# A change to a kernel

A Trainium2 kernel in Tile for eight cores. Each change is traced through the code before it is run; then its result is given, and at the end why.

## The inputs

From the reference program:

~~~python
kernel_name = 'mk_flamingo_gated_d1_seqx_r2_b094e6'
~~~

The reference program's inputs, by name, type and shape, before any split over the cores:

~~~text
x: bfloat16 [2, 1024, 2048]
ctx_4096: bfloat16 [2, 2048, 2048]
g_xattn: bfloat16 [1]
g_ffn: bfloat16 [1]
L0_xattn_x1_scale: bfloat16 [1]
L0_xattn_x1_zp: bfloat16 [1]
L0_xattn_x2_scale: bfloat16 [1]
L0_xattn_x2_zp: bfloat16 [1]
L0_ffn_W_up: bfloat16 [2048, 2048]
L0_ffn_gate_w: bfloat16 [4, 2048]
L0_ffn_expert_bias: bfloat16 [4]
L0_ffn_lora_A: bfloat16 [4, 8, 2048]
L0_ffn_lora_B: bfloat16 [4, 2048, 8]
~~~

## The kernel

This version passes the check below.

~~~python
from contextlib import ExitStack
import concourse.bass as bass
import concourse.tile as tile
from concourse import mybir
from concourse.libnrt import (
    PhysicalAddress,
    get_dma_mask_from_physical,
    logical_to_physical_core_id,
)
F32 = mybir.dt.float32
F16 = mybir.dt.float16
BF = mybir.dt.bfloat16
ALU = mybir.AluOpType
ACTF = mybir.ActivationFunctionType
ENG = mybir.EngineType
GROUPS = [list(range(8))]
P = 128
D = 2048
ARMS = 512
SHIFT = 1024.0
def input_shard_spec():
    return {
        "x": ("core_a", ("core_b", "hbm"), None),
        "ctx_4096": ("core_a", None, None),
    }
def _core(arm, rank):
    lg = arm.logical - arm.logical % 8 + rank
    ph = logical_to_physical_core_id(lg, arm.node_id_4, trn_type="TRN2")
    return ph, PhysicalAddress.from_phys(ph, node_id=arm.node_id_4)
def _bits(m):
    return bin(m).count("1")
def kernel(tc: tile.TileContext, ins: dict, outs: list) -> None:
    nc = tc.nc
    V, A, G, T, S = nc.vector, nc.scalar, nc.gpsimd, nc.tensor, nc.sync
    out = outs[0]
    x_in = ins["x"].rearrange("b (t p) d -> p (b t) d", p=P)
    c_in = ins["ctx_4096"].rearrange("b (i p) d -> p (b i) d", p=P)
    out_v = out.rearrange("b (r t p) o -> p (b r) t o", t=2, p=P)
    with ExitStack() as es:
        es.enter_context(
            tc.manual_schedule(engines={ENG.PE, ENG.DVE, ENG.Activation, ENG.Pool, ENG.SP})
        )
        const = es.enter_context(tc.tile_pool(name="const", bufs=1))
        work = es.enter_context(tc.tile_pool(name="work", bufs=1))
        psA = es.enter_context(tc.tile_pool(name="psA", bufs=4, space=bass.MemoryType.PSUM))
        psB = es.enter_context(tc.tile_pool(name="psB", bufs=4, space=bass.MemoryType.PSUM))
        sh = es.enter_context(tc.tile_pool(name="sh", bufs=1))
        stage = es.enter_context(tc.tile_pool(name="stage", bufs=1))
        K4 = 4096
        WARM = 32
        wpool = es.enter_context(tc.tile_pool(name="wt", bufs=1))
        def pa(shape, dt):
            return psA.tile(shape, dt, tag="pa", name="pa")
        def pb(shape, dt):
            return psB.tile(shape, dt, tag="pb", name="pb")
        sc2 = const.tile([P, 2], BF, name="sc2")
        sc1 = const.tile([P, 2], BF, name="sc1")
        scg = const.tile([P, 2], BF, name="scg")
        eb = const.tile([P, 4], BF, name="eb")
        q2ctx = ExitStack()
        q2pool = q2ctx.enter_context(tc.tile_pool(name="q2", bufs=1))
        cx = [q2pool.tile([P, D], BF, name=f"c{k}") for k in range(16)]
        cq = [c[:].bitcast(F16) for c in cx]
        xt = [sh.tile([P, D], BF, name=f"x{t}", offset=(4 + t) * K4) for t in range(2)]
        a_nat = const.tile([P, D], BF, name="a_nat")
        lb_nat = const.tile([P, 4, P], BF, name="lb_nat")
        def scalar_load(tile_, k, n):
            G.dma_start(out=tile_[:, k : k + 1], in_=ins[n][:].partition_broadcast(P))
        scalar_load(sc1, 0, "L0_xattn_x1_scale")
        scalar_load(sc1, 1, "L0_xattn_x1_zp")
        scalar_load(sc2, 0, "L0_xattn_x2_scale")
        scalar_load(sc2, 1, "L0_xattn_x2_zp")
        eps, junk1 = const.tile([P, 1], F32, name="eps"), const.tile([P, 1], F32, name="junk1")
        warm = const.tile([P, P], BF, name="warm")
        V.memset(eps[:], 1e-5)
        A.activation(junk1[:], eps[:], ACTF.Sqrt)
        for n in range(4):
            S.dma_start(out=xt[0][:, n * 512 : n * 512 + 512], in_=x_in[:, 0, n * 512 : n * 512 + 512])
        for n in range(2):
            S.dma_start(out=xt[1][:, n * 1024 : n * 1024 + 1024], in_=x_in[:, 1, n * 1024 : n * 1024 + 1024])
        S.dma_start(out=a_nat[0:32, :], in_=ins["L0_ffn_lora_A"].rearrange("e r h -> (e r) h"))
        S.dma_start(out=a_nat[32:36, :], in_=ins["L0_ffn_gate_w"][:, :])
        for n in range(2):
            S.dma_start(out=cx[0][:, n * 1024 : n * 1024 + 1024], in_=c_in[:, 0, n * 1024 : n * 1024 + 1024])
        for k in (1, 2, 3):
            S.dma_start(out=cx[k][:], in_=c_in[:, k, :])
        for k, n in enumerate(("g_xattn", "g_ffn")):
            S.dma_start(out=scg[:, k : k + 1], in_=ins[n][:].partition_broadcast(P))
        for k in (4, 5, 6):
            S.dma_start(out=cx[k][:], in_=c_in[:, k, :])
        idb = const.tile([P, P], BF, name="idb")
        idh = const.tile([P, P], F16, name="idh")
        for idt in (idb, idh):
            G.memset(idt[:], 0.0)
            G.affine_select(
                out=idt[:], in_=idt[:], compare_op=ALU.not_equal, fill=1.0, base=0,
                pattern=[[-1, P]], channel_multiplier=1,
            )
        lbT = const.tile([P, 512], BF, name="lbT")
        zm = [const.tile([P, P], BF, name=f"zm{t}") for t in range(2)]
        inv = const.tile([P, 2], F32, name="inv")
        zz = const.tile([P, 2], F32, name="zz")
        nz1 = const.tile([P, 1], F32, name="nz1")
        nz2 = const.tile([P, 1], F32, name="nz2")
        th = const.tile([P, 2], F32, name="th")
        cs = const.tile([P, 1], F32, name="cs")
        cxs = const.tile([P, 1], F32, name="cxs")
        czz = const.tile([P, 1], F32, name="czz")
        cfs = th[:, 1:2]
        qx = [stage.tile([P, D], F16, name=f"qx{t}") for t in range(2)]
        q1T = work.tile([P, 16, 2 * P], F16, name="q1T")
        xp = [sh.tile([P, D], F32, name="xp0", offset=0), work.tile([P, D], F32, name="xp1")]
        wtm = [wpool.tile([P, 16, P], BF, name=f"wtm{p}") for p in range(2)]
        wta = [wpool.tile([P, 8, 16 * P], BF, name=f"wta{p}") for p in range(2)]
        AT = const.tile([P, 16, 36], BF, name="AT")
        ccA = ExitStack()
        def send_w():
            G.tensor_tensor(hold[:], wtm[0][:, 15, 0:1], wtm[1][:, 15, 0:1], ALU.add)
            cc = ccA.enter_context(
                tc.collective(replica_groups=GROUPS, sems=10, shared_outs=[w[:] for w in wta])
            )
            for arm in tc.SwitchCoreId([ENG.Pool], n=ARMS):
                me = arm.logical % 8
                def end(p, slot, d, sem):
                    _, at = _core(arm, me ^ d)
                    return bass.Dst(wta[p][:, slot, :], rid=at.rid, pnc=at.pnc, write_sem=sem.sem)
                cross = get_dma_mask_from_physical(arm.pa.phys, _core(arm, me ^ 4)[0])
                assert _bits(cross) == 8
                def send(transfers):
                    cc.remote_dma_fused(
                        [bass.RemoteDMATransfer(dma_engine_mask=m, srcs=[src], dsts=dsts) for m, src, dsts in transfers]
                    )
                def own(p):
                    near, far = cc.sems[5 * p : 5 * p + 2]
                    src = wtm[p][:].rearrange("p a b -> p (a b)")
                    to_near = [end(p, me, d, near) for d in (0, 1, 2)]
                    to_far = (cross, src, [end(p, me, 4, far)])
                    send([(0xFFFF, src, to_near)])
                    send([to_far])
                def relay_far(p):
                    far, pair, die = cc.sems[5 * p + 1 : 5 * p + 4]
                    cc.wait_inc(far, 8, acquire=[wta[p][:, me ^ 4, :]])
                    send([(0xFFFF, wta[p][:, me ^ 4, :], [end(p, me ^ 4, 1, pair), end(p, me ^ 4, 2, die)])])
                def relay_near(p):
                    near, _, pair = cc.sems[5 * p : 5 * p + 3]
                    cc.wait_inc(near, 48, acquire=[wta[p][:, me ^ d, :] for d in (0, 1, 2)])
                    send([(0xFFFF, wta[p][:, me ^ 2, :], [end(p, me ^ 2, 1, pair)])])
                    cc.wait_inc(pair, 32, acquire=[wta[p][:, me ^ d, :] for d in (3, 5)])
                def last(p):
                    die, pair2 = cc.sems[5 * p + 3 : 5 * p + 5]
                    cc.wait_inc(die, 16, acquire=[wta[p][:, me ^ 6, :]])
                    send([(0xFFFF, wta[p][:, me ^ 6, :], [end(p, me ^ 6, 1, pair2)])])
                    cc.wait_inc(pair2, 16, acquire=[wta[p][:, me ^ 7, :]])
                G.tensor_copy(hold[:], cx[14][:, 0:1])
                own(0)
                relay_far(0)
                relay_near(0)
                last(0)
                own(1)
                relay_far(1)
                relay_near(1)
                last(1)
        def quant_a(k, eng=V, sl=slice(0, D)):
            if eng is not A:
                eng.tensor_scalar(cq[k][:, sl], cx[k][:, sl], inv[:, 1:2], zz[:, 1:2], ALU.mult, ALU.add)
            else:
                A.activation(cq[k][:, sl], cx[k][:, sl], ACTF.Identity, bias=zz[:, 1:2], scale=inv[:, 1:2])
        halves = (slice(0, 1024), slice(1024, D))
        def quant_b(k, sl=slice(0, D), eng=V):
            eng.tensor_scalar(cq[k][:, sl], cq[k][:, sl], SHIFT, SHIFT + 255.0, ALU.max, ALU.min)
        def load_c(k):
            V.memset(cx[k][:, 0:2], 0.0)
            S.dma_start(out=cx[k][:], in_=c_in[:, k, :])
        def small(name, w=1):
            return const.tile([P, w], F32, name=name)
        sta = [const.tile([P, 4, 6], F32, name=f"sta{t}") for t in range(2)]
        stb = [const.tile([P, 4, 6], F32, name=f"stb{t}") for t in range(2)]
        def stat(st, src, n):
            V.bn_stats(st[:, n, :], src[:, n * 512 : (n + 1) * 512])
        def rstd(st, tag):
            mv, rs = small(f"mv{tag}", 2), small(f"rs{tag}")
            V.bn_aggr(mv[:], st[:].rearrange("p a b -> p (a b)"))
            sd = small(f"sd{tag}")
            A.activation(sd[:], mv[:, 1:2], ACTF.Sqrt, bias=eps[:])
            return mv, sd, rs
        def ln_coef(t):
            mv, sd, nm, a1, b1 = (small(f"{n}a{t}", w) for n, w in (("mv", 2), ("sd", 1), ("nm", 1), ("a1", 1), ("b1", 1)))
            V.bn_aggr(mv[:], sta[t][:].rearrange("p a b -> p (a b)"))
            A.activation(sd[:], mv[:, 1:2], ACTF.Sqrt, bias=epss[:], scale=ssq[:])
            V.tensor_scalar(nm[:], mv[:, 0:1], -1.0, None, ALU.mult)
            return sd, nm, a1, b1
        def ln_coef2(t, co, between):
            sd, nm, a1, b1 = co
            V.reciprocal(a1[:], sd[:])
            between()
            V.tensor_scalar(b1[:], nm[:], a1[:], zz[:, 0:1], ALU.mult, ALU.add)
        def ln_quant(t, co, lo, hi, step):
            a1, b1 = co[2:]
            sl = slice(lo * 512, hi * 512)
            if step == 0:
                V.tensor_scalar(qx[t][:, sl], xt[t][:, sl], a1[:], b1[:], ALU.mult, ALU.add)
            else:
                V.tensor_scalar(qx[t][:, sl], qx[t][:, sl], SHIFT, SHIFT + 255.0, ALU.max, ALU.min)
        def q_transpose(pt, t, lo, hi, at=0, evict=True):
            n = 4 * (hi - lo)
            for r in range(n):
                kc = 4 * lo + r
                T.transpose(pt[:, at + r, :], qx[t][:, kc * P : (kc + 1) * P], idh[:])
            if evict:
                evict_q(pt, t, lo, hi, at)
            return pt, t, lo, hi, at
        def evict_q(pt, t, lo, hi, at):
            A.activation(
                q1T[:, 4 * lo : 4 * hi, t * P : (t + 1) * P], pt[:, at : at + 4 * (hi - lo), :], ACTF.Identity, bias=nz1[:]
            )
        def x_prime_a(t):
            rsum = small(f"rsum{t}")
            A.activation(xp[t][:], qx[t][:], ACTF.Identity, bias=nz1[:], accum_out=rsum[:])
            return rsum
        def x_prime_b(t, rsum):
            nb = small(f"nb{t}")
            V.tensor_scalar(nb[:], rsum[:], czz[:], None, ALU.mult)
            return nb
        def x_prime_c(t, nb):
            A.activation(xp[t][:], xt[t][:], ACTF.Identity, bias=nb[:])
        accp = [pa, pb]
        acc = [[None] * 4, [None] * 4]
        def mm1(t, n, k):
            if k == 0:
                acc[t][n] = accp[t]([P, 512], F32)
            T.matmul(
                acc[t][n][:], q1T[:, k, t * P : (t + 1) * P], cq[k][:, n * 512 : (n + 1) * 512],
                start=(k == 0), stop=(k == 15),
            )
        def mm1_row(t, k):
            for n in range(4):
                mm1(t, n, k)
        hold = const.tile([P, 1], BF, name="hold")
        ssq, epss = small("ssq"), small("epss")
        wu = pb([P, 4, P], F32)
        def keep_warm(n):
            for k in range(n):
                T.matmul(wu[:, k % 4, :], warm[:], warm[:], start=True, stop=True)
        for n in range(3):
            stat(sta[0], xt[0], n)
            if n == 0:
                V.memset(warm[:], 0.0)
                keep_warm(WARM)
        G.tensor_tensor(ssq[:], sc1[:, 0:1], sc1[:, 0:1], ALU.mult)
        G.tensor_scalar(epss[:], ssq[:], 1e-5, None, ALU.mult)
        G.tensor_scalar(zz[:, 0:1], sc1[:, 1:2], SHIFT, None, ALU.add)
        G.tensor_scalar(nz1[:], zz[:, 0:1], -1.0, None, ALU.mult)
        stat(sta[0], xt[0], 3)
        co0 = ln_coef(0)
        V.reciprocal(inv[:, 1:2], sc2[:, 0:1])
        stat(sta[1], xt[1], 0)
        G.tensor_scalar(zz[:, 1:2], sc2[:, 1:2], SHIFT, None, ALU.add)
        ln_coef2(0, co0, lambda: None)
        quant_a(0, A, halves[0])
        quant_a(0, G, halves[1])
        G.tensor_tensor(cs[:], sc1[:, 0:1], sc2[:, 0:1], ALU.mult)
        G.tensor_scalar(nz2[:], zz[:, 1:2], -1.0, None, ALU.mult)
        wts = const.tile([P, 4], F32, name="wts")
        for e in range(4):
            G.memset(wts[:, e : e + 1], float(4 - e))
        def mm1_012(k):
            for n in range(3):
                mm1(1, n, k)
        def pq(n):
            return pb([P, n, P], F16)
        ln_quant(0, co0, 0, 1, 0)
        ln_quant(0, co0, 0, 1, 1)
        q_transpose(pq(4), 0, 0, 1)
        stat(sta[1], xt[1], 1)
        pt_ = pa([P, 16, 64], BF)
        for hc in range(16):
            T.transpose(pt_[:, hc, 0:36], a_nat[0:36, hc * P : (hc + 1) * P], idb[0:36, 0:36])
        A.copy(AT[:], pt_[:, :, 0:36])
        quant_b(0, halves[0])
        stat(sta[1], xt[1], 2)
        quant_b(0, halves[1])
        mm1_row(0, 0)
        keep_warm(1)
        quant_a(1, G, slice(768, D))
        quant_a(1, A, slice(0, 768))
        stat(sta[1], xt[1], 3)
        co1 = ln_coef(1)
        quant_b(1, slice(0, 768))
        ln_coef2(1, co1, lambda: quant_b(1, slice(768, D)))
        mm1_row(0, 1)
        quant_a(2, G, halves[1])
        quant_a(2, A, halves[0])
        ln_quant(1, co1, 0, 1, 0)
        quant_b(2, halves[0])
        ln_quant(1, co1, 0, 1, 1)
        q_transpose(pq(4), 1, 0, 1)
        mm1(0, 0, 2)
        mm1(0, 1, 2)
        quant_a(3, G)
        quant_b(2, halves[1])
        load_c(7)
        load_c(8)
        mm1(0, 2, 2)
        mm1(0, 3, 2)
        ln_quant(0, co0, 1, 4, 0)
        ln_quant(0, co0, 1, 4, 1)
        quant_b(3)
        A.activation(th[:], scg[:], ACTF.Tanh)
        A.activation(junk1[:], eps[:], ACTF.Sqrt)
        ptx = pq(8)
        for k in range(3):
            mm1_012(k)
        q_transpose(ptx, 0, 1, 3)
        ln_quant(1, co1, 1, 4, 0)
        ln_quant(1, co1, 1, 4, 1)
        mm1_row(0, 3)
        mm1_012(3)
        late = q_transpose(ptx, 1, 1, 2, evict=False)
        q_transpose(ptx, 0, 3, 4, 4)
        evict_q(*late)
        quant_a(4, G)
        quant_b(4)
        load_c(9)
        for arm in tc.SwitchCoreId([ENG.SP], n=ARMS):
            for p in range(2):
                r0 = p * 1024 + arm.logical % 8 * P
                S.dma_start_transpose(out=wtm[p][:], in_=ins["L0_ffn_W_up"][r0 : r0 + P, :])
        mm1_row(0, 4)
        quant_a(5)
        quant_b(5)
        load_c(10)
        mm1_row(0, 5)
        q_transpose(ptx, 1, 2, 4)
        mm1_012(4)
        mm1_012(5)
        for k in range(6):
            mm1(1, 3, k)
        rsum = [x_prime_a(t) for t in range(2)]
        LAST = 10
        on_pool = (6, 8, 10)
        for k in range(6, 17):
            if k < 16:
                if k == 14:
                    send_w()
                if k < 15:
                    quant_a(k, G if k in on_pool else A if k == 12 else V)
                else:
                    for sl in halves:
                        quant_a(k, V, sl)
                        quant_b(k, sl)
            if 6 < k < 15:
                quant_b(k - 1)
                if 9 < k + 4 < 16:
                    load_c(k + 4)
            if k == 14:
                quant_b(k)
            if k == 10:
                V.tensor_scalar(cxs[:], th[:, 0:1], cs[:], None, ALU.mult)
                V.tensor_scalar(czz[:], cxs[:], nz2[:], None, ALU.mult)
            if k == 11:
                nb = [x_prime_b(t, rsum[t]) for t in range(2)]
            if k == 13:
                x_prime_c(0, nb[0])
            if k == 15:
                x_prime_c(1, nb[1])
        for k in range(6, LAST):
            mm1_row(0, k)
            mm1_row(1, k)
        x1 = xp
        h = [q[:].bitcast(BF) for q in qx]
        hT = [sh.tile([P, 16, P], BF, name=f"hT{t}", offset=(2 + t) * K4) for t in range(2)]
        def evict1(t, n):
            sl = slice(n * 512, (n + 1) * 512)
            V.scalar_tensor_tensor(x1[t][:, sl], acc[t][n][:], cxs[:], xp[t][:, sl], ALU.mult, ALU.add)
            if n > 0:
                stat(stb[t], x1[t], n - 1)
            if n == 3:
                stat(stb[t], x1[t], 3)
        def ln2(t):
            mv, sd, rs = rstd(stb[t], f"b{t}")
            V.reciprocal(rs[:], sd[:])
            nm = small(f"nmb{t}")
            V.tensor_scalar(nm[:], mv[:, 0:1], rs[:], -1.0, ALU.mult, ALU.mult)
            for n in range(4):
                sl = slice(n * 512, (n + 1) * 512)
                if n % 2 == 0:
                    A.activation(h[t][:, sl], x1[t][:, sl], ACTF.Identity, bias=nm[:], scale=rs[:])
                else:
                    V.tensor_scalar(h[t][:, sl], x1[t][:, sl], rs[:], nm[:], ALU.mult, ALU.add)
        def h_transpose(t, half):
            pt = pa([P, 8, P], BF)
            for k in range(8):
                hc = 8 * half + k
                T.transpose(pt[:, k, :], h[t][:, hc * P : (hc + 1) * P], idb[:])
            dst = hT[t][:, 8 * half : 8 * half + 8, :]
            if half == 0:
                A.copy(dst[:, 0:4, :], pt[:, 0:4, :])
                A.copy(dst[:, 4:8, :], pt[:, 4:8, :])
            else:
                V.tensor_copy(dst, pt[:])
        zT = [const.tile([P, P], BF, name=f"zT{t}") for t in range(2)]
        def gate(t):
            pg = pa([P, 36], F32)
            for hc in range(16):
                T.matmul(pg[:], hT[t][:, hc, :], AT[:, hc, :], start=(hc == 0), stop=(hc == 15))
            lg, mx, wm, wx, oh = (
                small(f"lg{t}", 4), small(f"mx{t}"), small(f"wm{t}", 4), small(f"wx{t}"), small(f"oh{t}", 4)
            )
            V.tensor_tensor(lg[:], pg[:, 32:36], eb[:], ALU.add)
            V.tensor_reduce(mx[:], lg[:], mybir.AxisListType.X, ALU.max)
            V.scalar_tensor_tensor(wm[:], lg[:], mx[:], wts[:], ALU.is_equal, ALU.mult)
            V.tensor_reduce(wx[:], wm[:], mybir.AxisListType.X, ALU.max)
            V.tensor_scalar(oh[:], wm[:], wx[:], None, ALU.is_equal)
            V.tensor_tensor(
                zm[t][:].rearrange("p (j e r) -> p j e r", j=4, e=4),
                pg[:, 0:32].rearrange("p (e r) -> p e r", e=4).unsqueeze(1).broadcast_to([P, 4, 4, 8]),
                oh[:].unsqueeze(1).unsqueeze(3).broadcast_to([P, 4, 4, 8]),
                ALU.mult,
            )
        def z_transpose(t):
            pz = pa([P, P], BF)
            T.transpose(pz[:], zm[t][:], idb[:])
            A.copy(zT[t][:], pz[:])
        def lb_transpose():
            for o in range(1):
                V.transpose(
                    lbT[:].rearrange("q (p o) -> q o p", o=16),
                    lb_nat[:].rearrange("p e (o r) -> p o e r", r=8),
                )
        for k in range(LAST, 14):
            mm1_row(0, k)
        for n in range(4):
            for k in (14, 15):
                mm1(0, n, k)
            evict1(0, n)
            if n == 1:
                V.memset(eb[:], 0.0)
                V.memset(lb_nat[:, :, 0:2], 0.0)
                S.dma_start(out=eb[:], in_=ins["L0_ffn_expert_bias"][:].partition_broadcast(P))
                S.dma_start(out=lb_nat[:], in_=ins["L0_ffn_lora_B"].rearrange("e (p o) r -> p e (o r)", p=P))
        ln2(0)
        lb_transpose()
        for k in range(LAST, 14):
            mm1_row(1, k)
        def mm1_end(n):
            for k in (14, 15):
                mm1(1, n, k)
        mm1_end(0)
        evict1(1, 0)
        mm1_end(1)
        mm1_end(2)
        h_transpose(0, 0)
        mm1_end(3)
        h_transpose(0, 1)
        for n in range(1, 4):
            evict1(1, n)
        ccA.close()
        q2ctx.close()
        pieces = [(0, b, 2) for b in (0, 2, 4, 6)] + [(1, b, 1) for b in (0, 2, 4, 1, 3, 6, 5, 7)]
        def parts_of(k):
            return {len(pieces) - 1: [(0, 3), (3, 6), (6, 8)], len(pieces) - 2: [(0, 6), (6, 8)]}.get(k, [(0, 8)])
        gpool = es.enter_context(tc.tile_pool(name="gather", bufs=1))
        ga = [gpool.tile([P, 8, w * 256], BF, name=f"ga{k}") for k, (_, _, w) in enumerate(pieces)]
        ccB = ExitStack()
        cb = ccB.enter_context(
            tc.collective(replica_groups=GROUPS, sems=sum(len(parts_of(k)) for k in range(len(pieces))), shared_outs=[g[:] for g in ga])
        )
        po = {}
        def slot(k):
            t, b, w = pieces[k]
            c = b % 2 * 256
            return po[t, b // 2][:, c : c + w * 256]
        def bank(t, j, pool):
            po[t, j] = pool([P, 512], F32)
        def lora(t):
            for j in range(4):
                sl = slice(32 * j, 32 * j + 32)
                T.matmul(
                    po[t, j][:], zT[t][sl, :], lbT[sl, :],
                    start=(t, j) not in begun, stop=True,
                )
        begun = set()
        def base(k, lora_last=False, lo=0, hi=16):
            t, b, w = pieces[k]
            o = slot(k).rearrange("q (a b) -> q a b", a=2 * w)
            r = b % 4 * 2
            for hc in range(lo, hi):
                rhs = wta[b // 4][:].rearrange("q r (k o) -> q r k o", k=16)[:, r : r + 2 * w, hc, :]
                T.matmul(
                    o, hT[t][:, hc, :], rhs, start=lora_last and hc == 0, stop=not lora_last and hc == 15,
                    skip_group_check=not lora_last,
                )
            if lora_last:
                begun.add((t, b // 2))
        def finish(k):
            t, b, w = pieces[k]
            sl = slice(b * 256, (b + w) * 256)
            V.scalar_tensor_tensor(ga[k][:, 0, :], slot(k), cfs, x1[t][:, sl], ALU.mult, ALU.add)
            for arm in tc.SwitchCoreId([ENG.Pool], n=ARMS):
                me = arm.logical % 8
                ph, at = _core(arm, 0)
                parts = parts_of(k)
                sems = cb.sems[sum(len(parts_of(i)) for i in range(k)) :]
                if me == 0:
                    if k == 0:
                        cb.wait_entry_barrier(synchronizes=[g[:, 1:8, :] for g in ga])
                    for i, (lo, hi) in enumerate(parts):
                        lo = max(lo, 1)
                        total = sum(_bits(get_dma_mask_from_physical(_core(arm, r)[0], ph)) for r in range(lo, hi))
                        cb.wait_inc(sems[i], total, acquire=[ga[k][:, lo:hi, :]])
                else:
                    i = next(i for i, (lo, hi) in enumerate(parts) if lo <= me < hi)
                    cb.remote_dma(
                        ga[k][:, me, :], ga[k][:, 0, :], remote_sem=sems[i], pid=at.pnc, routing_id=at.rid,
                        dma_engine_mask=get_dma_mask_from_physical(arm.pa.phys, ph),
                    )
            for arm in tc.SwitchCoreId([ENG.SP], n=ARMS):
                if arm.logical % 8 == 0:
                    for lo, hi in parts:
                        S.dma_start(out=out_v[:, lo:hi, t, sl], in_=ga[k][:, lo:hi, :])
        for j in range(4):
            bank(0, j, pb)
        base(0, True)
        gate(0)
        ln2(1)
        base(1, True, 0, 12)
        z_transpose(0)
        base(1, True, 12, 16)
        lora(0)
        finish(0)
        finish(1)
        h_transpose(1, 0)
        h_transpose(1, 1)
        base(2)
        finish(2)
        gate(1)
        base(3, False, 0, 12)
        z_transpose(1)
        base(3, False, 12, 16)
        finish(3)
        for j in range(4):
            bank(1, j, pb if j < 3 else pa)
        lora(1)
        for k in range(4, len(pieces)):
            base(k)
            finish(k)
        ccB.close()
~~~

## The check

Each version is built for the chip and then run in the instruction-level simulator with its race detector on. The run must end, and the outputs must be finite and agree with the reference within bounds. A version can fail by a data race, a semaphore race, a deadlock, NaN or inf, wrong values, a read of memory that it has not written, or a refusal by the build. The simulator fills memory that was never written with NaN and refuses most reads of bytes that still belong to an earlier tile. Tile gives a tile its slot at its first write; tiles of one tag take their slots in the order in which the code first writes them, while other ready work may be reordered; a deadlock over slots is found when the kernel is built. The race detector takes semaphore waits and drains, with what follows from them, as order. Queue order serves between TensorE's matmuls and transposes, except in the row-tile case below; on another engine it does not order a compute instruction's write after an earlier compute instruction's read, whatever the distance. It also counts as data races, when nothing orders them, two engines on one PSUM bank and 32-partition quadrant, reads included; two matmuls from different row tiles of one tiling mode into one bank and quadrant; and two Pool instructions in which different Q7 cores both read or both write the same 16 partitions, the cores being counted from each operand's start partition. A wait on an engine's compute instruction covers its earlier compute instructions. Most reads of SBUF or PSUM bytes last written under another tensor's name are refused, padding included.

## Change 1, to the kernel above

~~~diff
--- before.py
+++ after.py
@@ -110,12 +110,15 @@
         qx = [stage.tile([P, D], F16, name=f"qx{t}") for t in range(2)]
         q1T = work.tile([P, 16, 2 * P], F16, name="q1T")
         xp = [sh.tile([P, D], F32, name="xp0", offset=0), work.tile([P, D], F32, name="xp1")]
-        wtm = [wpool.tile([P, 16, P], BF, name=f"wtm{p}") for p in range(2)]
         wta = [wpool.tile([P, 8, 16 * P], BF, name=f"wta{p}") for p in range(2)]
         AT = const.tile([P, 16, 36], BF, name="AT")
+        def own_slot(p, me):
+            return wta[p][:, me, :].rearrange("q (k o) -> q k o", k=16)
         ccA = ExitStack()
         def send_w():
-            G.tensor_tensor(hold[:], wtm[0][:, 15, 0:1], wtm[1][:, 15, 0:1], ALU.add)
+            for arm in tc.SwitchCoreId([ENG.Pool], n=ARMS):
+                me = arm.logical % 8
+                G.tensor_tensor(hold[:], wta[0][:, me, 0:1], wta[1][:, me, 0:1], ALU.add)
             cc = ccA.enter_context(
                 tc.collective(replica_groups=GROUPS, sems=10, shared_outs=[w[:] for w in wta])
             )
@@ -132,8 +135,8 @@
                     )
                 def own(p):
                     near, far = cc.sems[5 * p : 5 * p + 2]
-                    src = wtm[p][:].rearrange("p a b -> p (a b)")
-                    to_near = [end(p, me, d, near) for d in (0, 1, 2)]
+                    src = wta[p][:, me, :]
+                    to_near = [end(p, me, d, near) for d in (1, 2)]
                     to_far = (cross, src, [end(p, me, 4, far)])
                     send([(0xFFFF, src, to_near)])
                     send([to_far])
@@ -143,7 +146,7 @@
                     send([(0xFFFF, wta[p][:, me ^ 4, :], [end(p, me ^ 4, 1, pair), end(p, me ^ 4, 2, die)])])
                 def relay_near(p):
                     near, _, pair = cc.sems[5 * p : 5 * p + 3]
-                    cc.wait_inc(near, 48, acquire=[wta[p][:, me ^ d, :] for d in (0, 1, 2)])
+                    cc.wait_inc(near, 32, acquire=[wta[p][:, me ^ d, :] for d in (1, 2)])
                     send([(0xFFFF, wta[p][:, me ^ 2, :], [end(p, me ^ 2, 1, pair)])])
                     cc.wait_inc(pair, 32, acquire=[wta[p][:, me ^ d, :] for d in (3, 5)])
                 def last(p):
@@ -324,7 +327,7 @@
         for arm in tc.SwitchCoreId([ENG.SP], n=ARMS):
             for p in range(2):
                 r0 = p * 1024 + arm.logical % 8 * P
-                S.dma_start_transpose(out=wtm[p][:], in_=ins["L0_ffn_W_up"][r0 : r0 + P, :])
+                S.dma_start_transpose(out=own_slot(p, arm.logical % 8), in_=ins["L0_ffn_W_up"][r0 : r0 + P, :])
         mm1_row(0, 4)
         quant_a(5)
         quant_b(5)
~~~

### Trace

**Step 1. The diff, hunk by hunk.**
- Hunk 1: the two `wtm` tiles leave pool `wpool`, 4096 bytes per partition each. A helper `own_slot(p, me)` views `wta[p][:, me, :]` as [128, 16, 128].
- Hunk 1, `send_w`: the Pool add into `hold` moves inside a new Pool `SwitchCoreId` and reads column 0 of slot `me` of both `wta` tiles.
- Hunk 2, `own`: the source becomes `wta[p][:, me, :]`, and near destinations go from d = 0, 1, 2 to d = 1, 2.
- Hunk 3, `relay_near`: the near count goes from 48 to 32 and d = 0 leaves the acquire list.
- Hunk 4: the SP transposes write `own_slot(p, arm.logical % 8)`.

**Step 2. Shape and address of the new transpose output.** The tile is `wta[p]` = [128, 8, 2048] BF. Slot `me` begins at byte me·4096 of the tile and holds 2048 elements; `"q (k o) -> q k o", k=16` gives o = 128. The old `wtm` [128, 16, 128] was sent as `"p a b -> p (a b)"`, so element (k, o) sat at 128k + o. The new view puts it at the same index in the slot. The Trainium skill asks of a DMA transpose an SBUF destination, a 2-byte dtype, a partition count that is a multiple of 16 and 32-byte alignment. BF, 128 partitions and steps of 4096 bytes meet these, and it remains on SP. The layout read by `base` is therefore unchanged.

**Step 3. Does anything remote also write slot `me` on core `me`?** Listing writes arriving at core c by slot:
- `own`: from c^1 into slot c^1, from c^2 into c^2, from c^4 into c^4.
- `relay_far`: c^1 sends its slot (c^1)^4 = c^5 on `pair`; c^2 sends (c^2)^4 = c^6 on `die`.
- `relay_near`: c^1 sends (c^1)^2 = c^3 on `pair`.
- `last`: c^1 sends (c^1)^6 = c^7 on `pair2`.

For c = 0 that is slots 1, 2, 4, 5, 6, 3, 7; for c = 5 it is 4, 7, 1, 0, 3, 6, 2. Slot c is absent in both. The local transpose and the remote writes are disjoint, and all eight slots get exactly one writer.

**Step 4. Semaphore counts.** Each destination under mask 0xFFFF adds 16, as the old 48 for three senders shows. `near` on core c now gets 16 from c^1 and 16 from c^2: total 32, and `cc.wait_inc(near, 32, ...)` needs both. There is no partial wait another increment could satisfy. `far` still waits for 8 from one sender, `pair` for 16 + 16, `die` and `pair2` for 16. For p = 1 the slice `5 * p : 5 * p + 3` takes sems 5, 6, 7, apart from p = 0. Were 48 left in place the wait would starve; it was lowered with the destination, so no wait starves.

**Step 5. Who writes the source before `own` reads it?** `own(0)` sends from slot `me`, which the SP arm wrote by a DMA. Before the collective opens, Pool runs `G.tensor_tensor(hold[:], wta[0][:, me, 0:1], wta[1][:, me, 0:1], ALU.add)`. Its two inputs are written by the two transposes, each one `dma_start_transpose`, so the dependency is on DMA completion. Column 0 replaces the old last block, 15; a wait on the DMA's full count covers the whole output, since an intermediate count does not say which bytes landed. The send itself also names the whole slot as its source. Read after write is ordered.

**Step 6. Could remote traffic meet a transpose still in flight?** The Trainium skill's debugging page warns that crossbar transposes overlapping remote writes can hang every DMA ring. The `hold` add precedes `tc.collective(...)` in Pool's order and waits for both transposes. A core thus joins the collective only after its own transposes are done, and peers' sends are behind that collective's entry. The printed lines do not show how entry is implemented, but cb's `wait_entry_barrier` shows that one exists. The added switch contains only this add and stays in front of the collective, so the position of the guard is preserved.

**Step 7. Is a local write before opening incompatible with `shared_outs`?** The tile now gets its slot at the SP transposes. `wpool` has bufs=1 and the two `wta` names are separate, so no earlier tile occupies the space. Every core allocates identically, so remote addresses still agree. The collective does not overwrite a slot no peer targets (step 3). The use of `ga` shows a shared tile holding a local part: `ga[k][:, 0, :]` is written by DVE and on core 0 never acquired. Dropping d = 0 from the acquire list has that precedent; what the builder does with a write made before opening is not visible.

**Step 8. PE reads of the own slot.** `base` reads `r : r + 2 * w` of `wta[b // 4]`. For piece 0 that is slots 0 to 3. On core 2, slots 0, 1 and 3 come through Pool acquires and slot 2 from the SP DMA. Pool waited for that DMA in the `hold` add, and its later `wait_inc` instructions follow it. PE waiting on the acquire inherits the DMA's completion, besides its direct dependency on the transpose. For b = 7, w = 1, slots 6 and 7 of `wta[1]` are read; on core 7 slot 6 is remote and slot 7 local, with the same chain. Every range has at least one remote slot, so the Pool path is always there. No later write touches the own slot, which also leaves the outgoing DMA's reads without a write-after-read hazard.

**Step 9. Neighbours and names.** `hold` is first written inside a switch arm; the passing code first wrote `wtm` in an SP arm, so that form builds. The add's operands are SBUF [128, 1] BF, legal on Pool, with equal start partitions. The next `hold` write, `G.tensor_copy(hold[:], cx[14][:, 0:1])`, has the same core-to-partition map, so no different Q7 cores write one 16-partition group. The closures in `send_w` use the second loop's `arm`, and `me` is rebound there. No `wtm` reference remains: the add, `own` and the transpose were the three uses. Space shrinks by 8192 bytes.

**Step 10. Weighing.** Counts, slot coverage, layout and source order all agree. The riskiest new access is the local transpose into a tile later given as `shared_outs`, read by PE with no acquire. It is closed by the `hold` add on `wta[0][:, me, 0:1]` and `wta[1][:, me, 0:1]`, which places both DMAs before the collective. The residual doubt is the builder's treatment of shared tiles written before opening. The forecast is a pass.

Verdict before the run: it passes the check (chance of passing: 82 in 100).

### Result

The version passed the check.

## Why change 1 passed

A near version read memory that it had not written, or went out of bounds:

~~~text
concourse.bass_interp.WorkerFailure: Worker process crashed during simulation: 2 (exit code 1), 3 (exit code 1), 4 (exit code 1), 5 (exit code 1), 6 (exit code 1), 7 (exit code 1), 8 (exit code 1)
Worker 2 raised RuntimeError: Attempt to read data for sbuf tensor wta0_197 (id: 51) accessed memory that's uninitialized
(The other workers' errors are in this exception's `raised`, and on stderr.)
~~~

From that version to this one:

~~~diff
--- before.py
+++ after.py
@@ -117,5 +117,7 @@
         ccA = ExitStack()
         def send_w():
-            G.tensor_tensor(hold[:], wta[0][:, 0, 0:1], wta[1][:, 0, 0:1], ALU.add)
+            for arm in tc.SwitchCoreId([ENG.Pool], n=ARMS):
+                me = arm.logical % 8
+                G.tensor_tensor(hold[:], wta[0][:, me, 0:1], wta[1][:, me, 0:1], ALU.add)
             cc = ccA.enter_context(
                 tc.collective(replica_groups=GROUPS, sems=10, shared_outs=[w[:] for w in wta])
~~~

The riskiest point is the guard in front of the collective. Once `wtm` is gone, each core's only locally written slot is `wta[p][:, me, :]`, filled by the SP arm through `own_slot(p, arm.logical % 8)`. The Pool add in `send_w` must read that same slot: then its operands exist on every core, and Pool waits for both transposes before `tc.collective(...)` opens.

The near version read slot 0 on every core: `wta[0][:, 0, 0:1]`. Only the core with `me` = 0 transposes into slot 0. Elsewhere slot 0 is filled only by a peer's send, and the add, which stands in front of the collective, waits for no send. The message fits: workers 2 to 8 crash, seven of eight, and worker 2's error names `wta0_197` as uninitialized. The first worker, likely the core with `me` = 0, is not listed.

The differing lines are the added `SwitchCoreId` and `me` in place of 0. The rule, from the check and the message, is that most reads of unwritten SBUF memory are refused, this add's among them.

The rest holds by count. Two near senders (c^1, c^2) add 16 each, matching `cc.wait_inc(near, 32, ...)`, and no peer writes slot c on core c.

The trace in hindsight. The forecast was right. Step 5 decides: it pairs the add's `me` slot with the transposes that wrote it; steps 3 and 4 recount correctly.

Step 8 is false: "Pool waited for that DMA in the `hold` add, and its later `wait_inc` instructions follow it." By default `wait_inc` executes nothing on Pool; later accesses of the acquired buffers wait for the count. PE's read of the own slot is ordered by the direct dependency on the transpose, which the step mentions as an extra. The closing claim "so the Pool path is always there" falls with it. Step 10 repeats the error where it lets the `hold` add close PE's read: that add holds Pool, and PE's read is ordered by its own dependency on the transpose.

The pass settles, for the simulator, step 7's doubt about writing a shared tile before the collective opens. Step 6's account of peers entering rests on unprinted lines and remains open for the chip (not run).

To carry over. When a staging tile is folded into a per-core slot of a shared buffer, check that every local read before the collective indexes the slot this core itself wrote, and that sender counts and waits drop together.
